# A change to a kernel

A Trainium2 kernel in raw Bass. Each change is traced through the code before it is run; then its result is given, and at the end why.

## The inputs

From the reference program:

~~~python
kernel_name = 'mk_flamingo_gated_d1_seqx_r4_9af99c'
~~~

The reference program's inputs, by name, type and shape:

~~~text
x: float32 [8, 256, 256]
ctx_1024: float32 [8, 120, 256]
g_xattn: float32 [1]
g_ffn: float32 [1]
L0_xattn_W: float32 [256, 256]
L0_xattn_b: float32 [256]
L0_ffn_expert_sel: float32 [64, 256]
L0_ffn_keys: float32 [64, 256, 128]
L0_ffn_values: float32 [64, 128, 256]
~~~

## The kernel

This version passes the check below. Parts that the changes do not touch are left out, as marked.

~~~python
from contextlib import ExitStack
import concourse.bass as bass
from concourse import mybir
from concourse.bass import ds
F32 = mybir.dt.float32
BF16 = mybir.dt.bfloat16
I32 = mybir.dt.int32
U32 = mybir.dt.uint32
ALU = mybir.AluOpType
ACT = mybir.ActivationFunctionType
AX = mybir.AxisListType
P = 128
EPS = 1e-5
TABLES = "natural_log_exp_and_others"
class At:
    def __init__(self, offset, register=None, step=0):
        self.offset, self.register, self.step = offset, register, step
    def __add__(self, n):
        return At(self.offset + n, self.register, self.step)
    def __sub__(self, n):
        return self + -n
    @property
    def value(self):
        return self.offset if self.register is None else self.register * self.step + self.offset
    def div(self, n):
        return At(self.offset // n, self.register, self.step // n)
    def mod(self, n):
        return self.offset % n
def after(engine, semaphore, count, each=1):
    if not isinstance(count, At):
        count = At(count)
    if count.register is None and count.offset <= 0:
        return
    engine.wait_ge(semaphore, count.value * each)
def flamingo_block(nc, x, ctx, g_xattn, g_ffn, w_q, b_q, expert_sel, keys, values, out):
    B, S, D = x.shape
    M = ctx.shape[1]
    E = expert_sel.shape[0]
    F = keys.shape[2]
    K = 4
    N = B * S
    C = D // P
    T = N // P
    TB = S // P
    MS = M + E
    OS = D + E
    W = D + 1
    Q = 4
    H = P // Q
    PITCH = P + N
    NOWHERE = float(1 << 20)
    FR = 2
    FE = 16
    RB = 5
    R = 10
    ALONE = 40
    MIXED = "eeqeeqeeeqeeqeeqe" * 2
    GROUPS = 2
    TILES = ALONE + len(MIXED)
    QUADS = MIXED.count("q")
    GE, GQ = (MIXED.count(kind) // GROUPS for kind in "eq")
    V = 2
    REST = 25
    RING = 3
    PAIRS = R // 2
    UNITS = N * K // H - Q * Q
    SPARE = Q * (QUADS + REST * V)
    PAIR = 2 * M
    PT = 2 * TB
    ADDED = (1, 3, 6, 8, 10, 13)
    LATE = 24
# ... lines 72 to 77 left out
    x_slots = nc.dram_tensor("x_slots", [E * PITCH, W], F32).ap()
    slot_blocks = x_slots.rearrange("(e b r) w -> e b (r w)", e=E, r=FR)
    y_rows = nc.dram_tensor("y_rows", [N * K, D], F32).ap()
    y_tiles = y_rows.rearrange("(t p k) d -> p t (k d)", p=P, k=K)
    with ExitStack() as stack:
        def sb(name, shape, dt=F32):
            return stack.enter_context(nc.sbuf_tensor(name, shape, dt))
        def sem(name):
            return stack.enter_context(nc.semaphore(name))
        bank = stack.enter_context(nc.psum_tensor("bank", [P, 8, 512], F32))
        keys_sb = sb("keys_sb", [P, E * C, F])
# ... lines 89 to 101 left out
        hidT = shared[:, 0:2 * RING * P].rearrange("p (u n) -> p u n", u=2 * RING)
# ... lines 103 to 110 left out
        result_at = by_place[:, 0:TILES + REST * V].bitcast(U32)
# ... lines 112 to 122 left out
        before = sb("before", [P, P], BF16)
# ... lines 124 to 164 left out
        alone_rows = sb("alone_rows", [1, ALONE], I32)
# ... lines 166 to 170 left out
        xg = rows[:, 0:R, :]
        y_sb = rows[:, R:2 * R, 0:D]
        xgT = xT
# ... lines 174 to 180 left out
        pSel, pBq = bank[:, 1, 256:256 + C * E], bank[:, 1, 0:C]
        def pT(i): return bank[:, i, :]
        def pH(i): return bank[:, (3, 6, 7)[i], 0:2 * P]
        def pY(i): return bank[:, 4 + i, :]
        def pSum(i): return bank[:, 6 + i, 0:D]
        end_ps, total_ps = bank[0:E, 5, 2 * UNITS:2 * UNITS + 1], bank[0:1, 5, 2 * UNITS + 4:2 * UNITS + 5]
# ... lines 187 to 202 left out
        p_R, p_picked, p_pos, p_row, p_rows = (sem(f"p_{n}") for n in ("R", "picked", "pos", "row", "rows"))
        scattered = [sem(f"scattered{i}") for i in range(RB)]
        padding_ok, padded, late_in = sem("padding_ok"), sem("padded"), sem("late_in")
        r_count, r_own, r_first, r_units, r_end, r_unit, r_block, r_table, gates_ok = (
            sem(n) for n in ("r_count", "r_own", "r_first", "r_units", "r_end", "r_unit", "r_block", "r_table",
                             "gates_ok"))
        xg_in = [sem(f"xg_in{i}") for i in range(PAIRS)]
        e_T, e_Tc, e_H, e_h, e_Y, e_y, e_at, e_keys, e_values = (
            sem(f"e_{n}") for n in ("T", "Tc", "H", "h", "Y", "y", "at", "keys", "values"))
        y_out = [sem(f"y_out{i}") for i in range(PAIRS)]
# ... lines 213 to 215 left out
        CONSTS = 11
        TABLE = 4
        block = stack.enter_context(nc.Block())
        def live(t):
            return 0 <= t < T
# ... lines 221 to 226 left out
        def unit_of_batch(b):
            return next(n for n, (first, last) in enumerate(units) if first <= b < last)
        def group_of_tile(t):
            return next(n for n, (first, last) in enumerate(groups) if first <= t < last)
        CONTEXT_T = {1: 1, 4: 2, 8: 3}
        CONTEXT_M = {0: 1, 2: 2, 5: 3, 9: 4}
        CONTEXT_BS = {1: 1, 3: 2, 6: 3, 10: 4}
        STAT_T = {1: 1, 3: 2, 6: 3, 10: 4}
        def ahead(t):
            return 0 <= t < 2
        def placed_in(s):
            return [t for t in (s - 3, s - 2) if live(t) and ahead(t) == (t == s - 2)]
        def kind_of(t):
            return "e" if t < ALONE else MIXED[t - ALONE] if t < TILES else "q"
        def expert_at(t):
            return sum(kind_of(s) == "e" for s in range(t))
        def quad_at(t):
            return sum(kind_of(s) == "q" for s in range(t))
        quad_tiles = [t for t in range(TILES) if kind_of(t) == "q"]
        def slots_in(p):
            def landed(pair):
                return sum(16 if kind_of(t) == "e" else 16 * Q for t in (2 * pair, 2 * pair + 1))
            return At(sum(landed(n) for n in range(p.mod(PAIRS), p.offset + 1, PAIRS)), p.register, 2 * 16 * Q)
        def rows_by(p):
            return min(2 * p + 1, p + 2, TILES // 2 - 1) + 1
        def hidden_by(p):
            return min(p + 1, TILES // 2 - 1) + 1
        def begun(by, p):
            return range(by(p - 1) if p else 0, by(p))
        def rest_used(eng):
            eng.wait_ge(r_table, TABLE)
            return nc.values_load_multi_w_load_instructions(
                used_i[0:1, 1:2], engines=[eng.engine], min_val=0, max_val=REST * V,
                skip_runtime_bounds_check_because="it follows from a sum over experts of ceil((count - P) / H)")[1][0]
        def block_experts(eng, quad, quads):
            experts = nc.values_load_multi_w_load_instructions(
                expert_of[0:1, ds((quad.value) * Q, Q * quads)], engines=[eng.engine], min_val=0, max_val=E - 1,
                skip_runtime_bounds_check_because="they are sums over one expert's number at most")[1]
            return [experts[Q * n:Q * n + Q] for n in range(quads)]
        def rest_turns(eng, turn, used):
            with eng.If(used > 0):
                with eng.Fori(0, REST // PAIRS) as i:
                    for n in range(PAIRS):
                        with eng.If(used > i * R + n * V):
                            turn(At(TILES // 2 + n, i, PAIRS), At(QUADS + n * V, i, R))
        @block.sync
        def _(sp):
            def context_in(n):
                b = slice(2 * n, 2 * n + 2)
                sp.dma_start(ctx_sb[:, b, 0:D], ctx[b].rearrange("b m d -> m b d")).then_inc(ctx_in[n], 16)
            def tokens_in(b):
                sp.dma_start(xs[:, TB * b:TB * (b + 1), :].rearrange("p s d -> p (s d)"),
                             x_batches[:, b, :]).then_inc(x_in[b], 16)
            context_in(0)
            tokens_in(0)
            sp.dma_start(wq_sb, w_q.rearrange("(c p) q -> p c q", p=P)).then_inc(wq_in, 16)
            tokens_in(1)
            for n in range(1, B // 2):
# ... lines 285 to 289 left out
            def weights(n):
                sp.dma_start(keys_sb[:, n * C:(n + 8) * C, :], k_src[:, n * C:(n + 8) * C, :]).then_inc(weights_in, 16)
                sp.dma_start(values_sb[:, n:n + 8, :], v_src[:, n:n + 8, :]).then_inc(weights_in, 16)
            for n in range(0, E - LATE, 8):
                weights(n)
            sp.wait_ge(padding_ok, 2)
            for e in range(0, E, FE):
                sp.dma_start(slot_blocks[e:e + FE, 0:P // FR, :].rearrange("e b w -> b e w"),
                             padding[P // 4:P - P // 4].rearrange("b (e w) -> b e w", e=1).broadcast_to([P // FR, FE, FR * W])
                             ).then_inc(padded, 16)
            def rows_at(table, count):
                return nc.values_load_multi_w_load_instructions(
                    table, engines=[sp.engine], min_val=0, max_val=E * PITCH - P,
                    skip_runtime_bounds_check_because="they are slots of the expert or the padding in front")[1]
            def buffer_free(p):
                after(sp, e_h, p - PAIRS + 1)
            def load_last(t, first):
                sp.dma_start(xg[:, t % R, :], x_slots[ds(first, P), :]).then_inc(xg_in[t % R // 2], 16)
            def load_blocks(t, firsts):
                for a, first in enumerate(firsts):
                    sp.dma_start(xg[a * H:(a + 1) * H, t % R, :], x_slots[ds(first, H), :]).then_inc(xg_in[t % R // 2], 16)
            def late_weights(n):
                if n % 3 == 0:
                    first = E - LATE + n // 3 * 4
                    sp.dma_start(keys_sb[:, first * C:(first + 4) * C, :], k_src[:, first * C:(first + 4) * C, :]
                                 ).then_inc(late_in, 16)
                else:
                    first = E - LATE + n // 3 * 4 + n % 3 * 2 - 2
                    sp.dma_start(values_sb[:, first:first + 2, :], v_src[:, first:first + 2, :]).then_inc(late_in, 16)
            def turn_alone(first):
                at_rows = rows_at(alone_rows[0:1, first:first + R], R)
                for u in range(R):
                    if u % 2 == 0:
                        buffer_free(At((first + u) // 2))
                    load_last(first + u, at_rows[u])
                    n = first + u - R
                    if n >= 0 and n % 3 < 2 and n // 3 * 2 + n % 3 < LATE // 4 * 3:
                        late_weights(n // 3 * 2 + n % 3)
            def group_mixed(n):
# ... lines 329 to 331 left out
                for t in range(ALONE + n * each, ALONE + (n + 1) * each):
# ... lines 333 to 337 left out
                    else:
                        load_blocks(t, at_rows[q:q + Q])
                        q += Q
            sp.wait_ge(r_first, 1)
            sp.wait_ge(padded, 16 * E // FE)
            sp.wait_ge(a_S, T)
            sp.wait_ge(a_O, T)
            for n in range(RB):
                sp.wait_ge(scattered[n], 16 * K * len(range(n, T, RB)))
            for first in range(0, ALONE, R):
                turn_alone(first)
            sp.wait_ge(r_first, 2)
            sp.wait_ge(r_table, 1)
            for n in range(GROUPS):
                group_mixed(n)
            used = rest_used(sp)
            def turn(p, quad):
                at_rows = rows_at(rest_rows[0:1, ds(((quad - QUADS).value) * Q, Q * V)], Q * V)
                buffer_free(p)
                for u in range(V):
                    load_blocks(p.offset * 2 + u, at_rows[Q * u:Q * u + Q])
            rest_turns(sp, turn, used)
            def written(p):
                sp.wait_ge(y_out[p % PAIRS], 2 * 16 * len(range(p % PAIRS, p + 1, PAIRS)))
            for p in range(TILES // 2 - PAIRS, TILES // 2):
                written(p)
            with sp.If(used > 0):
                for n in range(REST):
                    with sp.If(used > n * V):
                        written(TILES // 2 + n)
            sp.wait_ge(gates_ok, 1)
            for t in range(T):
                after(sp, yg_in[t % 4], t // 4, 16)
                sp.dma_start(yg[:, t, :], y_tiles[:, t, :]).then_inc(yg_in[t % 4], 16)
            sp.wait_ge(out_done, 16 * (B + 1))
        @block.gpsimd
        def _(pool):
            pool.memset(ident[:], 0.0).then_inc(ident_zero, 1)
            pool.wait_ge(ident_zero, 1)
            pool.affine_select(out=ident[:], in_=ident[:], compare_op=ALU.not_equal, fill=1.0, base=0,
                               pattern=[[-1, P]], channel_multiplier=1).then_inc(ident_ok, 1)
            pool.memset(eps_col[:], EPS).then_inc(consts_ok, 1)
            pool.memset(ones_bf[:], 1.0).then_inc(ones_ok, 1)
            def iota(out, pattern, base=0, channel_multiplier=0):
                return pool.iota(out, pattern=pattern, base=base, channel_multiplier=channel_multiplier,
                                 allow_small_or_imprecise_dtypes=True)
            iota(iota_f[:], [[1, UNITS]]).then_inc(consts_ok, 1)
            iota(region_bf[:, 0, :], [[N, E]]).then_inc(consts_ok, 1)
            iota(region_bf[:, 1, :], [[P, E]], base=P).then_inc(consts_ok, 1)
            pool.wait_ge(ones_ok, 1)
            pool.affine_select(out=before[:], in_=ones_bf[:], compare_op=ALU.is_gt, fill=0.0, base=0,
                               pattern=[[1, P]], channel_multiplier=-1).then_inc(consts_ok, 1)
# ... lines 390 to 400 left out
            for t in range(T):
                pool.wait_ge(p_rows, 2 * (t + 1))
                pool.wait_ge(p_pos, t + 1)
                for k in range(K):
                    pool.indirect_dma_start(
                        x_slots, bass.IndirectOffsetOnAxis(ap=pos_i[:, t * K + k:t * K + k + 1].bitcast(U32), axis=0),
                        rows[:, t % RB * K + k, :], None,
                        bounds_check=last_slot, oob_is_err=False).then_inc(scattered[t % RB], 16)
            def scatter_results(p):
                pool.wait_ge(e_y, p + 1)
                for t in (2 * p, 2 * p + 1):
                    pool.indirect_dma_start(
                        y_rows, bass.IndirectOffsetOnAxis(ap=result_at[:, t:t + 1], axis=0), y_sb[:, t % R, :], None,
                        bounds_check=last_result, oob_is_err=False).then_inc(y_out[p % PAIRS], 16)
            for p in range(TILES // 2):
                scatter_results(p)
# ... lines 417 to 421 left out
        def _(pe):
            def context_T(n):
                pe.wait_ge(ctx_in[n], 16)
                after(pe, c_Mc, n + 1 if n else 0)
                after(pe, c_B, n + 1 if n else 0)
                for c in range(C):
                    for b in range(2):
                        mm = pe.transpose(ctx_ps[:, c * PAIR + b * M:c * PAIR + (b + 1) * M],
                                          ctx_sb[:, 2 * n + b, c * P:(c + 1) * P], ident[0:M, 0:M])
                mm.then_inc(c_T, 1)
            def context_M(n):
                first, last = units[n]
                pe.wait_ge(c_Tc, first // 2 + 1)
                after(pe, c_Mc, n)
                at, width = first % 2 * M, (last - first) * M
                for cq in range(C):
                    for c in range(C):
                        mm = pe.matmul(ctx_ps[:, cq * PAIR + at:cq * PAIR + at + width],
                                       wq_sb[:, c, cq * P:(cq + 1) * P],
                                       ctxT[:, c, at:at + width], start=c == 0, stop=c == C - 1)
                mm.then_inc(c_M, 1)
            def context_B(n):
                first, last = units[n]
                pe.wait_ge(c_Tc, first // 2 + 1)
                after(pe, c_Bc, n)
                after(pe, c_Sc, n)
                at, width = first % 2 * M, (last - first) * M
                for c in range(C):
                    mm = pe.matmul(pBias[:, 0:width], col_sb[:, c, :], ctxT[:, c, at:at + width],
                                   start=c == 0, stop=c == C - 1)
                mm.then_inc(c_B, 1)
            def context_S(n):
                first, last = units[n]
                pe.wait_ge(c_Tc, first // 2 + 1)
                for b in range(first, last):
                    at = b % 2 * M
                    for c in range(C):
                        mm = pe.matmul(pCS[:, (b - first) * E:(b - first + 1) * E], ctxT[:, c, at:at + M],
                                       m_sb[:, c, 0, M:MS], start=c == 0, stop=c == C - 1)
                mm.then_inc(c_S, 1)
            def x_T(t):
                pe.wait_ge(x_in[t // TB], 16)
                after(pe, a_Tc, t)
                for c in range(C):
                    mm = pe.transpose(pX[:, c * P:(c + 1) * P], xs[:, t, c * P:(c + 1) * P], ident[:])
                mm.then_inc(a_T, 1)
            def stat_T(n):
                pe.wait_ge(a_std, n + 1)
                after(pe, a_stc, n)
                first, last = groups[n]
                for t in range(first, last):
                    mm = pe.transpose(pStat[:, (t - first) * P:(t - first + 1) * P], mv1[:, t, :], ident[:])
                mm.then_inc(a_st, 1)
            def choices(t, mask):
                for k in range(K):
                    mm = pe.matmul(rank_ps, mask[:], chosen[:, t % 4, k, :], start=False, stop=False,
                                   skip_group_check=True)
                return mm
# ... lines 480 to 499 left out
            def ranks(t):
                pe.wait_ge(b_hot, t + 1)
                after(pe, p_picked, t)
                if t == 0:
                    for n in range(2):
                        pe.matmul(rank_ps, ones_bf[0:1, :], region_bf[:, n, :], start=n == 0, stop=False,
                                  skip_group_check=True)
                else:
                    choices(t - 1, from_)
                choices(t, before).then_inc(p_R, 1)
# ... lines 510 to 524 left out
            def attended(t):
                b = t // TB
                pe.wait_ge(a_PTc, t + 1)
                pe.wait_ge(c_Sc, unit_of_batch(b) + 1)
                after(pe, a_x2, t)
                after(pe, b_u, t)
                pe.matmul(pO, probsT[:, t % 2, :], ctx_sb[:, b, :], start=True, stop=True).then_inc(a_O, 1)
# ... lines 532 to 570 left out
            pe.matmul(lead_ps, lead[:], unit_of[:], start=True, stop=True).then_inc(r_block, 1)
            pe.matmul(expert_ps, expert_col[:], unit_of[:], start=True, stop=True).then_inc(r_block, 1)
            pe.wait_ge(weights_in, 16 * 2 * (E - LATE) // 8)
            def slots_T(p, ring):
                after(pe, xg_in[p.mod(PAIRS)], slots_in(p))
                for u in range(2):
                    for c in range(C):
                        mm = pe.transpose(pT(ring)[:, u * D + c * P:u * D + (c + 1) * P],
                                          xg[:, 2 * p.mod(PAIRS) + u, c * P:(c + 1) * P], ident[:])
                mm.then_inc(e_T, 1)
            def hidden(u, ring, expert):
                for c in range(C):
                    mm = pe.matmul(pH(ring)[:, u * P:(u + 1) * P], keys_sb[:, expert * C + c, :],
                                   xgT[:, 2 * ring + u, c * P:(c + 1) * P], start=c == 0, stop=c == C - 1)
                return mm
            def hidden_quad(u, ring, quad):
                after(pe, e_keys, quad + 1, Q)
                for a in range(Q):
                    for c in range(C):
                        at = c * P + a * H
                        mm = pe.matmul(pH(ring)[:, u * P + a * H:u * P + (a + 1) * H],
                                       keys_now[quad.mod(2)][:, a, c * F:(c + 1) * F],
                                       xgT[:, 2 * ring + u, at:at + H], start=c == 0, stop=c == C - 1)
                return mm
            def result(u, ring, bank_of, expert):
                return pe.matmul(pY(bank_of)[:, u * D:(u + 1) * D], hidT[:, 2 * ring + u, :], values_sb[:, expert, :],
                                 start=True, stop=True)
            def result_quad(u, ring, bank_of, quad):
                after(pe, e_values, quad + 1, Q)
                for a in range(Q):
                    mm = pe.matmul(pY(bank_of)[a * H:(a + 1) * H, u * D:(u + 1) * D],
                                   hidT[:, 2 * ring + u, a * H:(a + 1) * H], values_now[:, quad.mod(2), a, :],
                                   start=True, stop=True, tile_position=(0, a * H))
                return mm
            pe.wait_ge(c_Mc, len(units))
            for n in range(8):
                pe.matmul(bank[:, 7, 0:D], ident[:], values_sb[:, 0, :], start=True, stop=True)
            pe.wait_ge(r_table, TABLE)
            for p in range(TILES // 2):
                for n in begun(rows_by, p):
                    slots_T(At(n), n % RING)
                for n in begun(hidden_by, p):
                    if n == ALONE // 2:
                        pe.wait_ge(late_in, 16 * 3 * LATE // 4)
                    pe.wait_ge(e_Tc, n + 1)
                    for u in range(2):
                        t = 2 * n + u
                        mm = (hidden(u, n % RING, expert_at(t)) if kind_of(t) == "e" else
                              hidden_quad(u, n % RING, At(quad_at(t))))
                    mm.then_inc(e_H, 1)
                pe.wait_ge(e_h, p + 1)
                after(pe, e_y, p - 1)
                for u in range(2):
                    t = 2 * p + u
                    mm = (result(u, p % RING, p % 2, expert_at(t)) if kind_of(t) == "e" else
                          result_quad(u, p % RING, p % 2, At(quad_at(t))))
                mm.then_inc(e_Y, 1)
            used = rest_used(pe)
            def turn(p, quad):
                slots_T(p, 0)
                after(pe, e_Tc, p + 1)
                for u in range(V):
                    mm = hidden_quad(u, 0, quad + u)
                mm.then_inc(e_H, 1)
                after(pe, e_h, p + 1)
                for u in range(V):
                    mm = result_quad(u, 0, 0, quad + u)
                mm.then_inc(e_Y, 1)
            rest_turns(pe, turn, used)
            pe.transpose(bank[0:M, 0, 0:P], ident[:, 0:M], ident[:]).then_inc(experts_done, 1)
            for n, t in enumerate(ADDED + (T - 1,)):
# ... lines 642 to 651 left out
        def _(act):
# ... lines 653 to 657 left out
            def context_T(n):
                act.wait_ge(c_T, n + 1)
                after(act, c_B, n + 1 if n else 0)
                after(act, c_S, n + 1 if n else 0)
                act.copy(ctxT.rearrange("p c m -> p (c m)"), ctx_ps).then_inc(c_Tc, 1)
            def context_M(n):
                first, last = units[n]
                act.wait_ge(c_M, n + 1)
                act.copy(m_sb[:, :, first:last, 0:M],
                         ctx_ps.rearrange("p (c b m) -> p c b m", c=C, b=2)[:, :, first % 2:first % 2 + last - first, :]
                         ).then_inc(c_Mc, 1)
            def context_B(n):
                first, last = units[n]
                act.wait_ge(c_B, n + 1)
                after(act, c_S, n + 1 if n else 0)
                act.copy(bias_sb[:, first * M:last * M], pBias[:, 0:(last - first) * M]).then_inc(c_Bc, 1)
            def context_S(n):
                first, last = units[n]
                act.wait_ge(c_S, n + 1)
                act.copy(ctx_sb[:, first:last, D:OS],
                         pCS.rearrange("p (b e) -> p b e", b=2)[:, 0:last - first, :]).then_inc(c_Sc, 1)
            def deviation(n):
                first, last = groups[n]
                act.wait_ge(a_var, last)
                act.activation(ln1[:, first:last], mv1[:, first:last, 1], ACT.Ln, bias=eps_col[:]).then_inc(a_ln, 1)
                act.wait_ge(a_ln, n + 1)
                act.activation(mv1[:, first:last, 1], ln1[:, first:last], ACT.Exp, scale=0.5).then_inc(a_std, 1)
            def stat_T(n):
                first, last = groups[n]
                act.wait_ge(a_st, n + 1)
                after(act, a_S, last - 2 * PT)
                at = first % (2 * PT)
                act.copy(statT[:, at:at + last - first, :].rearrange("p t n -> p (t n)"),
                         pStat[:, 0:(last - first) * P]).then_inc(a_stc, 1)
            def x_T(t):
                act.wait_ge(a_T, t + 1)
                after(act, a_S, t - 1)
                act.copy(xT[:, t % 2, :], pX).then_inc(a_Tc, 1)
# ... lines 696 to 710 left out
            def chances(t):
                act.wait_ge(b_u, t + 1)
                act.wait_ge(b_rstd, t + 1)
                after(act, b_score, t - 1)
                act.activation(odds[:, t % 2, :], logit[:, t % 2, :], ACT.Exp, scale=rstd2[:, t:t + 1]).then_inc(b_odds, 1)
                act.wait_ge(b_odds, t + 1)
                after(act, b_at, t - 1)
                act.activation(score[:, t % 2, :], odds[:, t % 2, :], ACT.Copy, bias=-1.0, scale=-1.0).then_inc(b_score, 1)
            def row_copies(t):
                n = t % RB * K
                act.wait_ge(p_row, t + 1)
                act.copy(rows[:, n:n + K, D:W],
                         result_row[:, t * K:(t + 1) * K].rearrange("p (k a) -> p k a", a=1)).then_inc(p_rows, 1)
                act.copy(rows[:, n + 1:n + K, 0:D],
                         rows[:, n:n + 1, 0:D].broadcast_to([P, K - 1, D])).then_inc(p_rows, 1)
            def deviation_behind(t):
                act.wait_ge(b_var, t + 1)
                act.activation(ln2[:, t:t + 1], mv2[:, t, 1:2], ACT.Ln, bias=eps_col[:]).then_inc(b_ln, 1)
                act.wait_ge(b_ln, t + 1)
                act.activation(rstd2[:, t:t + 1], ln2[:, t:t + 1], ACT.Exp, scale=-0.5).then_inc(b_rstd, 1)
            for s in range(T + 3):
# ... lines 732 to 756 left out
                if live(t):
# ... lines 758 to 761 left out
                    after(act, b_u, t - 1)
                    act.copy(own_dot[:, t % 2, :], pS[:, M:MS]).then_inc(b_own, 1)
                if live(s + 1):
                    x_T(s + 1)
# ... lines 766 to 773 left out
                t = s - 1
                if live(t) and not ahead(t):
                    deviation_behind(t)
            def rows_out(p, ring):
                after(act, e_T, p + 1)
                act.copy(xgT[:, 2 * ring:2 * ring + 2, :].rearrange("p u d -> p (u d)"), pT(ring)).then_inc(e_Tc, 1)
            def results_out(p, bank_of):
                after(act, e_Y, p + 1)
                after(act, y_out[p.mod(PAIRS)], p.div(PAIRS), 2 * 16)
                n = 2 * p.mod(PAIRS)
                act.copy(y_sb[:, n:n + 2, :], pY(bank_of).rearrange("p (u d) -> p u d", u=2)).then_inc(e_y, 1)
            for p in range(TILES // 2):
                for n in begun(rows_by, p):
                    rows_out(At(n), n % RING)
                results_out(At(p), p % 2)
            used = rest_used(act)
            def turn(p, quad):
                rows_out(p, 0)
                results_out(p, 0)
            rest_turns(act, turn, used)
            for b in range(B):
                for t in range(TB * b, TB * (b + 1)):
                    if t in ADDED:
                        act.wait_ge(y_sum, ADDED.index(t) + 1)
                        act.copy(xs[:, t, :], pSum(ADDED.index(t) % 2)).then_inc(y_added, 1)
                    if t == T - 1:
                        act.wait_ge(y_sum, len(ADDED) + 1)
                        act.copy(xs[:, t, D // 2:D], pSum(len(ADDED) % 2)[:, D // 2:D]).then_inc(y_added, 1)
                for part in ([slice(0, TB)] if b < B - 1 else [slice(0, 1), slice(1, TB)]):
                    tiles = range(TB * b + part.start, TB * b + part.stop)
                    for t in tiles:
# ... lines 805 to 808 left out
                        if t == T - 1:
                            act.wait_ge(y_added, len(ADDED) + 1)
                    act.dma_start(out_tiles[:, b, part, :], xs[:, tiles.start:tiles.stop, :]).then_inc(out_done, 16)
        @block.vector
        def _(dve):
            def stats_of_x(t):
                if t % TB == 0:
                    dve.wait_ge(x_in[t // TB], 16)
                dve.bn_stats(stats1[:, t, :], xs[:, t, :]).then_inc(a_stats, 1)
                dve.wait_ge(a_stats, t + 1)
                dve.bn_aggr(mv1[:, t, :], stats1[:, t, :]).then_inc(a_var, 1)
            def rstd_of_x(n):
                first, last = groups[n]
                dve.wait_ge(a_std, n + 1)
                dve.reciprocal(rstd1[:, first:last], mv1[:, first:last, 1]).then_inc(a_rstd, 1)
# ... lines 824 to 846 left out
            def picks(t):
                dve.wait_ge(p_R, t + 1)
                dve.tensor_tensor(picked[:, t % 2, :, :], chosen[:, t % 4, :, :],
                                  rank_ps.rearrange("p (a e) -> p a e", a=1).broadcast_to([P, K, E]),
                                  ALU.mult).then_inc(p_picked, 1)
            def places(t):
                dve.wait_ge(p_picked, t + 1)
                with nc.allow_low_precision(reason="one row number and zeros, added in float32 and exact"):
                    dve.tensor_reduce(pos_i[:, t * K:(t + 1) * K], picked[:, t % 2, :, :], AX.X, ALU.add).then_inc(p_pos, 1)
            def highest(t):
                group = group_of_tile(t)
                if t == groups[group][0]:
                    if t > 0:
                        rstd_of_x(group)
                    dve.wait_ge(a_rstd, group + 1)
                dve.wait_ge(a_S, t + 1)
                dve.tensor_reduce(top_dot[:, t:t + 1], pS[:, 0:M], AX.X, ALU.max, negate=True).then_inc(a_dot, 1)
                dve.wait_ge(a_dot, t + 1)
                dve.tensor_scalar(neg_max[:, t:t + 1], top_dot[:, t:t + 1], rstd1[:, t:t + 1], None,
                                  ALU.mult).then_inc(a_max, 1)
# ... lines 867 to 879 left out
            def best(t):
                dve.wait_ge(b_score, t + 1)
                dve.max(top[:, t, :], score[:, t % 2, :]).then_inc(b_top, 1)
            def best_at(t):
                dve.wait_ge(b_top, t + 1)
                dve.max_index(top_at[:, t % 2, :], top[:, t, :], score[:, t % 2, :]).then_inc(b_at, 1)
            def choose(t):
                dve.wait_ge(b_at, t + 1)
                after(dve, p_R, t - 2)
                dve.tensor_tensor(chosen[:, t % 4, :, :],
                                  iota_f[:, 0:E].rearrange("p (a e) -> p a e", a=1).broadcast_to([P, K, E]),
                                  top_at[:, t % 2, 0:K].rearrange("p (k a) -> p k a", a=1).broadcast_to([P, K, E]),
                                  ALU.is_equal).then_inc(b_hot, 1)
            def row(t):
                n = t % RB * K
                dve.wait_ge(b_rstd, t + 1)
                after(dve, scattered[t % RB], t // RB, 16 * K)
                dve.tensor_scalar(rows[:, n, 0:D], xs[:, t, :], mv2[:, t, 0:1], rstd2[:, t:t + 1],
                                  ALU.subtract, ALU.mult).then_inc(p_row, 1)
# ... lines 899 to 943 left out
            def own(*instructions):
                for ins in instructions:
                    ins.then_inc(r_own, 1)
                counted[0] += len(instructions)
                dve.wait_ge(r_own, counted[0])
            dve.wait_ge(r_count, 1)
            dve.tensor_scalar(alone_rows[:], rank_ps[0:1, 0:ALONE], float(-P), None, ALU.add).then_inc(r_first, 1)
            dve.tensor_scalar(mixed_rows[:, :, 0:GE], rank_ps[0:1, ALONE:E].rearrange("p (n u) -> p n u", u=GE),
                              float(-P), None, ALU.add).then_inc(r_first, 1)
            own(dve.tensor_tensor(on_diag[:], rank_ps[0:E, :], ident[0:E, 0:E], ALU.mult))
            own(dve.tensor_reduce(end_at[:], on_diag[:], AX.X, ALU.add))
# ... lines 955 to 970 left out
            dve.tensor_scalar(mixed_rows[:, :, GE:], row_f[:, 0:Q * QUADS].rearrange("p (n a) -> p n a", a=Q * GQ), 0.0,
                              None, ALU.max).then_inc(r_table, 1)
            dve.tensor_scalar(rest_rows[:, 0:UNITS - Q * QUADS], row_f[:, Q * QUADS:UNITS], 0.0, None,
                              ALU.max).then_inc(r_table, 1)
            dve.tensor_copy(expert_of[:, 0:UNITS], expert_ps).then_inc(r_table, 1)
            own(dve.tensor_scalar(used_i[:, 0:1], turns_i[:, 0:1], Q.bit_length() - 1, None, ALU.logical_shift_right))
            dve.tensor_scalar(used_i[:, 1:2], used_i[:, 0:1], float(-QUADS), 0.0, ALU.add, ALU.max).then_inc(r_table, 1)
            own(dve.reciprocal(gate, top[:, :, 0:K]),
                dve.tensor_scalar(gate_neg[:], gate_tanh[:, 1:2], -1.0, None, ALU.mult))
            def relu(p, ring):
                after(dve, e_H, p + 1)
                dve.tensor_scalar(hidT[:, 2 * ring:2 * ring + 2, :].rearrange("p u n -> p (u n)"), pH(ring), 0.0, None,
                                  ALU.max).then_inc(e_h, 1)
            def keep_places(p):
                after(dve, xg_in[p.mod(PAIRS)], slots_in(p))
                n = 2 * p.mod(PAIRS)
                dve.tensor_copy(result_at[:, ds(p.value * 2, 2)].rearrange("p (u a) -> p u a", a=1),
                                xg[:, n:n + 2, D:W]).then_inc(e_at, 1)
            def keys_out(quad, experts):
                for a, expert in enumerate(experts):
                    dve.tensor_copy(keys_now[quad.mod(2)][:, a, :],
                                    keys_sb[:, ds(expert * C, C), :].rearrange("p c f -> p (c f)")).then_inc(e_keys, 1)
            def values_out(quad, experts):
                for a, expert in enumerate(experts):
                    dve.tensor_copy(values_now[:, quad.mod(2), a, :],
                                    values_sb[:, ds(expert, 1), :].rearrange("p a n -> p (a n)")).then_inc(e_values, 1)
            experts = []
            for p in range(TILES // 2):
                for n in range(GROUPS):
                    if p == quad_tiles[n * GQ] // 2 - 4:
                        if n == 0:
                            dve.wait_ge(weights_in, 16 * 2 * (E - LATE) // 8)
                            dve.wait_ge(late_in, 16 * 3 * LATE // 4)
                            dve.wait_ge(r_table, TABLE)
                        experts += block_experts(dve, At(n * GQ), GQ)
                for n in begun(rows_by, p):
                    keep_places(At(n))
                for n in begun(hidden_by, p):
                    relu(At(n), n % RING)
                for quad, t in enumerate(quad_tiles):
                    if t // 2 == p + 4:
                        keys_out(At(quad), experts[quad])
                    if t // 2 == p + 2:
                        if quad >= 2:
                            dve.wait_ge(e_Y, quad_tiles[quad - 2] // 2 + 1)
                        values_out(At(quad), experts[quad])
            used = rest_used(dve)
            def turn(p, quad):
                experts = block_experts(dve, quad, V)
                keep_places(p)
                for u in range(V):
                    keys_out(quad + u, experts[u])
                after(dve, e_Y, p)
                for u in range(V):
                    values_out(quad + u, experts[u])
                relu(p, 0)
            rest_turns(dve, turn, used)
            dve.tensor_scalar(gate, gate, gate_neg[:, 0:1], None, ALU.mult).then_inc(gates_ok, 1)
            dve.wait_ge(gates_ok, 1)
            dve.wait_ge(experts_done, 1)
# ... lines 1031 to 1034 left out
            def combine(parts):
                n = mixed[0]
                for k in range(K):
                    for u, (t, at) in enumerate(parts):
                        after(dve, y_mixed, n + len(parts) * (k - 1) + u + 1)
                        dve.scalar_tensor_tensor(
                            out=xs[:, t, at], in0=yg[:, t, k * D + at.start:k * D + at.stop],
                            scalar=gate[:, t, k:k + 1], in1=xs[:, t, at], op0=ALU.mult, op1=ALU.add).then_inc(y_mixed, 1)
                mixed[0] = n + len(parts) * K
# ... lines 1044 to 1052 left out
_INS = ["x", "ctx_1024", "g_xattn", "g_ffn", "L0_xattn_W", "L0_xattn_b", "L0_ffn_expert_sel",
        "L0_ffn_keys", "L0_ffn_values"]
def kernel(**inputs):
# ... lines 1056 to 1060 left out
    for name in _INS:
        a = np.ascontiguousarray(inputs[name])
        arrays[f"in_{name}"] = a
        args.append(nc.dram_tensor(f"in_{name}", a.shape, mybir.dt.from_np(a.dtype), kind="ExternalInput").ap())
    out = nc.dram_tensor("out", arrays["in_x"].shape, F32, kind="ExternalOutput").ap()
# ... lines 1066 to 1068 left out
~~~

## The check

Each version is built for the chip and then run in the instruction-level simulator with its race detector on. The run must end, and the outputs must be finite and agree with the reference within bounds. A version can fail by a data race, a semaphore race, a deadlock, NaN or inf, wrong values, a read of memory that it has not written, or a refusal by the build. The simulator fills memory that was never written with NaN and refuses most reads of bytes that still belong to an earlier tile. The race detector takes semaphore waits and drains, with what follows from them, as order. Queue order serves between TensorE's matmuls and transposes, except in the row-tile case below; on another engine it does not order a compute instruction's write after an earlier compute instruction's read, whatever the distance. It also counts as data races, when nothing orders them, two engines on one PSUM bank and 32-partition quadrant, reads included; two matmuls from different row tiles of one tiling mode into one bank and quadrant; and two Pool instructions in which different Q7 cores both read or both write the same 16 partitions, the cores being counted from each operand's start partition. A wait on an engine's compute instruction covers its earlier compute instructions. Most reads of SBUF or PSUM bytes last written under another tensor's name are refused, padding included.

## Change 1, to the kernel above

~~~diff
--- before.py
+++ after.py
@@ -206,7 +206,7 @@
         r_count, r_own, r_first, r_units, r_end, r_unit, r_block, r_table, gates_ok = (
             sem(n) for n in ("r_count", "r_own", "r_first", "r_units", "r_end", "r_unit", "r_block", "r_table",
                              "gates_ok"))
-        xg_in = [sem(f"xg_in{i}") for i in range(PAIRS)]
+        xg_in, first_in = [sem(f"xg_in{i}") for i in range(PAIRS)], sem("first_in")
         e_T, e_Tc, e_H, e_h, e_Y, e_y, e_at, e_keys, e_values = (
             sem(f"e_{n}") for n in ("T", "Tc", "H", "h", "Y", "y", "at", "keys", "values"))
         y_out = [sem(f"y_out{i}") for i in range(PAIRS)]
@@ -245,14 +245,18 @@
         quad_tiles = [t for t in range(TILES) if kind_of(t) == "q"]
         def slots_in(p):
             def landed(pair):
-                return sum(16 if kind_of(t) == "e" else 16 * Q for t in (2 * pair, 2 * pair + 1))
+                return sum(16 if kind_of(t) == "e" else 16 * Q for t in (2 * pair, 2 * pair + 1) if t)
             return At(sum(landed(n) for n in range(p.mod(PAIRS), p.offset + 1, PAIRS)), p.register, 2 * 16 * Q)
         def rows_by(p):
-            return min(2 * p + 1, p + 2, TILES // 2 - 1) + 1
+            return min(2 * p + 2, p + 3, TILES // 2) if p >= 0 else 1
         def hidden_by(p):
-            return min(p + 1, TILES // 2 - 1) + 1
+            return min(p + 1 + (p > 1), TILES // 2)
+        def parts_of(p):
+            return [slice(0, 1), slice(1, 2)] if p == 0 else [slice(0, 2)]
+        def place_of(part, ring, last=RING - 1):
+            return last if part.start else ring
         def begun(by, p):
-            return range(by(p - 1) if p else 0, by(p))
+            return range(by(p - 1) if p or by is rows_by else 0, by(p))
         def rest_used(eng):
             eng.wait_ge(r_table, TABLE)
             return nc.values_load_multi_w_load_instructions(
@@ -302,9 +306,9 @@
                     table, engines=[sp.engine], min_val=0, max_val=E * PITCH - P,
                     skip_runtime_bounds_check_because="they are slots of the expert or the padding in front")[1]
             def buffer_free(p):
-                after(sp, e_h, p - PAIRS + 1)
+                after(sp, e_h, p - PAIRS + 1, 2)
             def load_last(t, first):
-                sp.dma_start(xg[:, t % R, :], x_slots[ds(first, P), :]).then_inc(xg_in[t % R // 2], 16)
+                sp.dma_start(xg[:, t % R, :], x_slots[ds(first, P), :]).then_inc(xg_in[t % R // 2] if t else first_in, 16)
             def load_blocks(t, firsts):
                 for a, first in enumerate(firsts):
                     sp.dma_start(xg[a * H:(a + 1) * H, t % R, :], x_slots[ds(first, H), :]).then_inc(xg_in[t % R // 2], 16)
@@ -316,8 +320,8 @@
                 else:
                     first = E - LATE + n // 3 * 4 + n % 3 * 2 - 2
                     sp.dma_start(values_sb[:, first:first + 2, :], v_src[:, first:first + 2, :]).then_inc(late_in, 16)
-            def turn_alone(first):
-                at_rows = rows_at(alone_rows[0:1, first:first + R], R)
+            def turn_alone(first, at_rows=None):
+                at_rows = at_rows or rows_at(alone_rows[0:1, first:first + R], R)
                 for u in range(R):
                     if u % 2 == 0:
                         buffer_free(At((first + u) // 2))
@@ -342,9 +346,11 @@
             sp.wait_ge(padded, 16 * E // FE)
             sp.wait_ge(a_S, T)
             sp.wait_ge(a_O, T)
+            first_rows = rows_at(alone_rows[0:1, 0:R], R)
             for n in range(RB):
                 sp.wait_ge(scattered[n], 16 * K * len(range(n, T, RB)))
-            for first in range(0, ALONE, R):
+            turn_alone(0, first_rows)
+            for first in range(R, ALONE, R):
                 turn_alone(first)
             sp.wait_ge(r_first, 2)
             sp.wait_ge(r_table, 1)
@@ -407,8 +413,9 @@
                         rows[:, t % RB * K + k, :], None,
                         bounds_check=last_slot, oob_is_err=False).then_inc(scattered[t % RB], 16)
             def scatter_results(p):
-                pool.wait_ge(e_y, p + 1)
                 for t in (2 * p, 2 * p + 1):
+                    if p == 0 or t % 2 == 0:
+                        pool.wait_ge(e_y, t + 1 if p == 0 else 2 * (p + 1))
                     pool.indirect_dma_start(
                         y_rows, bass.IndirectOffsetOnAxis(ap=result_at[:, t:t + 1], axis=0), y_sb[:, t % R, :], None,
                         bounds_check=last_result, oob_is_err=False).then_inc(y_out[p % PAIRS], 16)
@@ -571,16 +578,19 @@
             pe.matmul(lead_ps, lead[:], unit_of[:], start=True, stop=True).then_inc(r_block, 1)
             pe.matmul(expert_ps, expert_col[:], unit_of[:], start=True, stop=True).then_inc(r_block, 1)
             pe.wait_ge(weights_in, 16 * 2 * (E - LATE) // 8)
-            def slots_T(p, ring):
-                after(pe, xg_in[p.mod(PAIRS)], slots_in(p))
-                for u in range(2):
+            def slots_T(p, ring, part=slice(0, 2)):
+                if part.start == 0 and part.stop == 1:
+                    pe.wait_ge(first_in, 16)
+                else:
+                    after(pe, xg_in[p.mod(PAIRS)], slots_in(p))
+                for u in range(part.start, part.stop):
                     for c in range(C):
-                        mm = pe.transpose(pT(ring)[:, u * D + c * P:u * D + (c + 1) * P],
+                        mm = pe.transpose(pT(place_of(part, ring))[:, u * D + c * P:u * D + (c + 1) * P],
                                           xg[:, 2 * p.mod(PAIRS) + u, c * P:(c + 1) * P], ident[:])
-                mm.then_inc(e_T, 1)
-            def hidden(u, ring, expert):
+                mm.then_inc(e_T, part.stop - part.start)
+            def hidden(u, ring, expert, place):
                 for c in range(C):
-                    mm = pe.matmul(pH(ring)[:, u * P:(u + 1) * P], keys_sb[:, expert * C + c, :],
+                    mm = pe.matmul(pH(place)[:, u * P:(u + 1) * P], keys_sb[:, expert * C + c, :],
                                    xgT[:, 2 * ring + u, c * P:(c + 1) * P], start=c == 0, stop=c == C - 1)
                 return mm
             def hidden_quad(u, ring, quad):
@@ -606,36 +616,44 @@
             for n in range(8):
                 pe.matmul(bank[:, 7, 0:D], ident[:], values_sb[:, 0, :], start=True, stop=True)
             pe.wait_ge(r_table, TABLE)
+            def hidden_rows(n, part):
+                if n == ALONE // 2:
+                    pe.wait_ge(late_in, 16 * 3 * LATE // 4)
+                pe.wait_ge(e_Tc, 2 * n + part.stop)
+                for u in range(part.start, part.stop):
+                    t = 2 * n + u
+                    mm = (hidden(u, n % RING, expert_at(t), place_of(part, n % RING)) if kind_of(t) == "e" else
+                          hidden_quad(u, n % RING, At(quad_at(t))))
+                mm.then_inc(e_H, part.stop - part.start)
+            def results(p, part):
+                pe.wait_ge(e_h, 2 * p + part.stop)
+                after(pe, e_y, 2 * (p - 1) if p > 1 else 2 * p)
+                for u in range(part.start, part.stop):
+                    t = 2 * p + u
+                    mm = (result(u, p % RING, place_of(part, p % 2, 1), expert_at(t)) if kind_of(t) == "e" else
+                          result_quad(u, p % RING, p % 2, At(quad_at(t))))
+                mm.then_inc(e_Y, part.stop - part.start)
+            for part in parts_of(0):
+                slots_T(At(0), 0, part)
             for p in range(TILES // 2):
+                for n in begun(hidden_by, p):
+                    for part in parts_of(n):
+                        hidden_rows(n, part)
                 for n in begun(rows_by, p):
                     slots_T(At(n), n % RING)
-                for n in begun(hidden_by, p):
-                    if n == ALONE // 2:
-                        pe.wait_ge(late_in, 16 * 3 * LATE // 4)
-                    pe.wait_ge(e_Tc, n + 1)
-                    for u in range(2):
-                        t = 2 * n + u
-                        mm = (hidden(u, n % RING, expert_at(t)) if kind_of(t) == "e" else
-                              hidden_quad(u, n % RING, At(quad_at(t))))
-                    mm.then_inc(e_H, 1)
-                pe.wait_ge(e_h, p + 1)
-                after(pe, e_y, p - 1)
-                for u in range(2):
-                    t = 2 * p + u
-                    mm = (result(u, p % RING, p % 2, expert_at(t)) if kind_of(t) == "e" else
-                          result_quad(u, p % RING, p % 2, At(quad_at(t))))
-                mm.then_inc(e_Y, 1)
+                for part in parts_of(p):
+                    results(p, part)
             used = rest_used(pe)
             def turn(p, quad):
                 slots_T(p, 0)
-                after(pe, e_Tc, p + 1)
+                after(pe, e_Tc, p + 1, 2)
                 for u in range(V):
                     mm = hidden_quad(u, 0, quad + u)
-                mm.then_inc(e_H, 1)
-                after(pe, e_h, p + 1)
+                mm.then_inc(e_H, 2)
+                after(pe, e_h, p + 1, 2)
                 for u in range(V):
                     mm = result_quad(u, 0, 0, quad + u)
-                mm.then_inc(e_Y, 1)
+                mm.then_inc(e_Y, 2)
             rest_turns(pe, turn, used)
             pe.transpose(bank[0:M, 0, 0:P], ident[:, 0:M], ident[:]).then_inc(experts_done, 1)
             for n, t in enumerate(ADDED + (T - 1,)):
@@ -774,18 +792,30 @@
                 t = s - 1
                 if live(t) and not ahead(t):
                     deviation_behind(t)
-            def rows_out(p, ring):
-                after(act, e_T, p + 1)
-                act.copy(xgT[:, 2 * ring:2 * ring + 2, :].rearrange("p u d -> p (u d)"), pT(ring)).then_inc(e_Tc, 1)
-            def results_out(p, bank_of):
-                after(act, e_Y, p + 1)
+            def rows_out(p, ring, part=slice(0, 2)):
+                if part.stop == 1:
+                    act.wait_ge(e_T, 1)
+                else:
+                    after(act, e_T, p + 1, 2)
+                act.copy(xgT[:, 2 * ring + part.start:2 * ring + part.stop, :].rearrange("p u d -> p (u d)"),
+                         pT(place_of(part, ring))[:, part.start * D:part.stop * D]).then_inc(e_Tc, part.stop - part.start)
+            def results_out(p, bank_of, part=slice(0, 2)):
+                if part.stop == 1:
+                    act.wait_ge(e_Y, 1)
+                else:
+                    after(act, e_Y, p + 1, 2)
                 after(act, y_out[p.mod(PAIRS)], p.div(PAIRS), 2 * 16)
                 n = 2 * p.mod(PAIRS)
-                act.copy(y_sb[:, n:n + 2, :], pY(bank_of).rearrange("p (u d) -> p u d", u=2)).then_inc(e_y, 1)
+                act.copy(y_sb[:, n + part.start:n + part.stop, :],
+                         pY(place_of(part, bank_of, 1))[:, part.start * D:part.stop * D].rearrange("p (u d) -> p u d", d=D)
+                         ).then_inc(e_y, part.stop - part.start)
+            for part in parts_of(0):
+                rows_out(At(0), 0, part)
             for p in range(TILES // 2):
                 for n in begun(rows_by, p):
                     rows_out(At(n), n % RING)
-                results_out(At(p), p % 2)
+                for part in parts_of(p):
+                    results_out(At(p), p % 2, part)
             used = rest_used(act)
             def turn(p, quad):
                 rows_out(p, 0)
@@ -977,15 +1007,22 @@
             dve.tensor_scalar(used_i[:, 1:2], used_i[:, 0:1], float(-QUADS), 0.0, ALU.add, ALU.max).then_inc(r_table, 1)
             own(dve.reciprocal(gate, top[:, :, 0:K]),
                 dve.tensor_scalar(gate_neg[:], gate_tanh[:, 1:2], -1.0, None, ALU.mult))
-            def relu(p, ring):
-                after(dve, e_H, p + 1)
-                dve.tensor_scalar(hidT[:, 2 * ring:2 * ring + 2, :].rearrange("p u n -> p (u n)"), pH(ring), 0.0, None,
-                                  ALU.max).then_inc(e_h, 1)
-            def keep_places(p):
-                after(dve, xg_in[p.mod(PAIRS)], slots_in(p))
-                n = 2 * p.mod(PAIRS)
-                dve.tensor_copy(result_at[:, ds(p.value * 2, 2)].rearrange("p (u a) -> p u a", a=1),
-                                xg[:, n:n + 2, D:W]).then_inc(e_at, 1)
+            def relu(p, ring, part=slice(0, 2)):
+                if part.stop == 1:
+                    dve.wait_ge(e_H, 1)
+                else:
+                    after(dve, e_H, p + 1, 2)
+                dve.tensor_scalar(hidT[:, 2 * ring + part.start:2 * ring + part.stop, :].rearrange("p u n -> p (u n)"),
+                                  pH(place_of(part, ring))[:, part.start * P:part.stop * P], 0.0, None,
+                                  ALU.max).then_inc(e_h, part.stop - part.start)
+            def keep_places(p, part=slice(0, 2)):
+                if part.stop == 1:
+                    dve.wait_ge(first_in, 16)
+                else:
+                    after(dve, xg_in[p.mod(PAIRS)], slots_in(p))
+                n, each = 2 * p.mod(PAIRS) + part.start, part.stop - part.start
+                dve.tensor_copy(result_at[:, ds(p.value * 2 + part.start, each)].rearrange("p (u a) -> p u a", a=1),
+                                xg[:, n:n + each, D:W]).then_inc(e_at, each)
             def keys_out(quad, experts):
                 for a, expert in enumerate(experts):
                     dve.tensor_copy(keys_now[quad.mod(2)][:, a, :],
@@ -1003,16 +1040,19 @@
                             dve.wait_ge(late_in, 16 * 3 * LATE // 4)
                             dve.wait_ge(r_table, TABLE)
                         experts += block_experts(dve, At(n * GQ), GQ)
+                for n in begun(hidden_by, p):
+                    for part in parts_of(n):
+                        if n == 0:
+                            keep_places(At(0), part)
+                        relu(At(n), n % RING, part)
                 for n in begun(rows_by, p):
                     keep_places(At(n))
-                for n in begun(hidden_by, p):
-                    relu(At(n), n % RING)
                 for quad, t in enumerate(quad_tiles):
                     if t // 2 == p + 4:
                         keys_out(At(quad), experts[quad])
                     if t // 2 == p + 2:
                         if quad >= 2:
-                            dve.wait_ge(e_Y, quad_tiles[quad - 2] // 2 + 1)
+                            dve.wait_ge(e_Y, quad_tiles[quad - 2] // 2 * 2 + 2)
                         values_out(At(quad), experts[quad])
             used = rest_used(dve)
             def turn(p, quad):
@@ -1020,7 +1060,7 @@
                 keep_places(p)
                 for u in range(V):
                     keys_out(quad + u, experts[u])
-                after(dve, e_Y, p)
+                after(dve, e_Y, p, 2)
                 for u in range(V):
                     values_out(quad + u, experts[u])
                 relu(p, 0)
~~~

### Trace

1. The hunks in order.
 - `first_in`: one new semaphore.
 - `landed` leaves out t=0; `rows_by` and `hidden_by` are rewritten; `parts_of`, `place_of` and a new `begun` appear.
 - `buffer_free` waits `e_h` doubled; `load_last` sends t=0 to `first_in`.
 - `turn_alone` accepts preloaded registers; `first_rows` is loaded before the `scattered` waits.
 - `scatter_results` waits `e_y` in tile units, per tile for pair 0.
 - PE: `slots_T`, `hidden`, `hidden_rows`, `results` are split for pair 0; hidden now precedes slots_T in a trip; increments become 2 per pair.
 - ACT: `rows_out` and `results_out` take a part.
 - DVE: `relu` and `keep_places` take a part; relu precedes keep_places; the `e_Y` waits are doubled.

2. Schedules. `E` is 40+24=64, `TILES`=74, so 37 pairs. `rows_by(-1)`=1, then 2, 4, 5, 6; the begun lists are p=0:[1], p=1:[2,3], p=2:[4], p:[p+2], and p=35, 36: none. Pair 0 comes before the loop. `hidden_by` gives 1, 2, 4, 5, ...; the lists are [0], [1], [2,3], [4], then [p+1], and at p=36 none. Each pair occurs once on every engine, since all three use the same functions. DVE calls `keep_places(At(0), part)` once per part under `if n == 0`.

3. Counts for pair 0. `e_T`: 1 and 1, and ACT waits 1, then `after(act, e_T, p + 1, 2)`=2. `e_Tc`: PE waits `2 * n + part.stop`=1, then 2. `e_H`: DVE waits 1, then 2. `e_h`: PE waits 1, then 2. `e_Y`: ACT waits 1, then 2. `e_y`: Pool waits `t + 1`=1, then 2. For pair 20 each wait is 42 and each count is 42 after it. In the rest turns p+1 times 2 matches increments of 2. All agree.

4. Increments of 2 on compute instructions: `mm.then_inc(e_T, part.stop - part.start)`. The Trainium skill's overview lists compute semaphores as incremented by 1. Is 2 refused? That line does not describe a refusal, and `then_inc` carries a count. This is unprinted builder behaviour, so it stays a residual risk and not a finding.

5. `first_in` and `xg_in[0]`. Tile 0's load adds 16 to `first_in`, tile 1's adds 16 to `xg_in[0]`. `slots_in(0)` is 16, and for pair 5 is 16+32=48. Could t=10 raise `xg_in[0]` before the wait for 16 is met? Its load follows `after(sp, e_h, p - PAIRS + 1, 2)`: e_h>=2, which is relu of part 1. That DVE instruction follows DVE's own wait on `xg_in[0]` and follows `e_H`, hence PE's wait. Closed. t=10 is truthy, so it goes to `xg_in[0]` as counted.

6. Reuse of xg. Loads for pair p need relu of pair p-5. DVE's keep_places(n) comes before relu(n): for n=0 inside the same part loop; n=1 at trip 0 against trip 1; n=3 at trip 1 against 2; n=4 at trip 2 against 3. PE's transposes precede the matmul that raises `e_H`. Both readers are covered.

7. Transpose banks. `pT` is bank 0, 1 or 2. Part 0 of pair 0 uses bank 0, columns 0:D; part 1 uses bank 2, columns D:2D (`place_of` returns 2). ACT reads the same bank and columns, so no unwritten half is read. slots_T(1) uses bank 1. slots_T(2) writes bank 2 at p=1, after hidden(1) waited `e_Tc`>=4, which covers ACT's part-1 copy. slots_T(3) into bank 0 has the same cover. slots_T(p+2) later follows a wait of 2(p+1)+2, beyond the older pair p-1.

8. Bank 2 is now written earlier than before. Might ACT or DVE still be reading attention data there? Part of the attention allocation is unprinted. PE first waits `r_table`, after DVE's earlier work, and then `first_in`. SP issued that load after waiting all `scattered`; each scatter waited `p_rows`, so ACT's row copies through tile T-1 and its earlier work are done, and `a_S`, `a_O` are at T. What may follow on ACT in the printed code is SBUF statistics. Closed on the printed lines.

9. xgT slots: rows_out(0, part 1) writes slot 1 and hidden reads `2 * ring + u`=1; only the PSUM place differs. rows_out(p+2) overwrites pair p-1's slot, and its `e_T` comes from PE after hidden(p-1). For p=1, pair 3 overwrites pair 0, whose hidden ran at trip 0.

10. Hidden banks: pH is 3, 6, 7. Pair 0 uses 3 and 7, pair 1 uses 6, pair 2 uses 7, pair 3 uses 3, pair 4 uses 6. At p=2, hidden(2) needs relu(0, part 1) finished: results(0, part 1) waited `e_h`>=2. hidden(4) at p=3 follows results(1), which waited 4. DVE reads bank 3 while PE writes bank 7, so no same-bank pair. hidT of pair n replaces pair n-3; results(n-3) precede hidden(n) on PE, and relu waits on that hidden.

11. Result banks: pair 0 uses 4 and 5, pair 1 uses 5. Could results(1) overwrite part 1? `2 * (p - 1) if p > 1 else 2 * p` gives e_y>=2 at p=1, so both ACT copies are done. p=2 waits 2, p=3 waits 4: the last user of each bank. y_sb slots 0 and 1 are separate; pair 5 waits `y_out[0]`>=32.

12. Cycle check. p=1: PE waits e_Tc 4, from ACT's rows_out(1) in trip 0, fed by slots_T(1) of PE's trip 0. ACT then does results_out(0), needing `e_Y` from results(0), which needs relu(0). DVE gives relu(0) before keep_places(1). p=2: hidden(3) needs e_Tc 8, given in ACT's trip 1 before results_out(1), which needs nothing later from PE. Middle: at p=17 DVE waits late weights (last at n=25, t=35, pair 17, needing e_h>=26); e_h is already 36. PE's `late_in` wait remains at hidden(20), trip 19. No cycle.

13. Quad buffers. Quad pairs are 21, 22, 24, 26, 27, 29, 31, 33, 34, 36. keys_out for pair p+4 overwrites a quad at pair p+1 or earlier, and relu(p+1) precedes it. values_out for pair 24 at p=22 waits e_Y>=44, results(21); PE reaches that with relu(22) issued at DVE trip 21. Closed.

14. Rest turns. result_quad writes bank 4 after static pair 36 used it; PE's `after(pe, e_Tc, p + 1, 2)` waits ACT's rows_out(37), behind results_out(36). The printed SP counts of `y_out` are unchanged. Pool's rest branch is unprinted and not guessed at.

15. Result places: keep_places(0, part) precedes the matching relu, then PE, ACT's `e_y`, and Pool. Shapes are [P,1,1] on both sides. `first_rows` reads `alone_rows` after `r_first`>=1, which its writer raises. The part copies are [P,D] or [P,1,D] from PSUM by ACT, or [P,128] by DVE: legal.

16. Weighing. No fault was found. The riskiest new access is part 1's transpose into bank 2 and its result into bank 5. The first closes by the `scattered`/`first_in` chain and the `e_Tc` wait before slots_T(2), the second by the `e_y`>=2 wait before results(1). The increment of 2 and the unprinted Pool lines remain as uncertainty. The forecast is a pass.

Verdict before the run: it passes the check (chance of passing: 82 in 100).

### Result

The version passed the check. It also gave the right result on a Trainium2 chip.

## Why change 1 passed

A near version failed with a data race:

~~~text
PsumBankConflict: PSUM bank conflict (core 0): Activation READ(bank) and the earlier PE WRITE(bank) both use PSUM bank 0, partitions 0-31, and nothing orders them: the earlier instruction is PE instruction #347 and engine Activation is only synchronized with PE instructions through #345.
Prior Instruction I-2505 :  PE Matmult out=[dt.float32@bank_set+384:[[4096, 128], [1, 128]]] in=[dt.float32@ident_set:[[128, 128], [1, 128]], dt.float32@rows_set+385:[[5140, 128], [1, 128]]] start_tensor_calc=True stop_tensor_calc=True is_transpose=True tile_size=(128, 128) tile_position=(0, 0)  update:S[e_T]++1
[cut]
~~~

From that version to this one (the hunks that bear on the fault; 3 others are left out):

~~~diff
--- before.py
+++ after.py
@@ -254,4 +254,6 @@
         def parts_of(p):
             return [slice(0, 1), slice(1, 2)] if p == 0 else [slice(0, 2)]
+        def place_of(part, ring, last=RING - 1):
+            return last if part.start else ring
         def begun(by, p):
             return range(by(p - 1) if p or by is rows_by else 0, by(p))
@@ -584,10 +586,10 @@
                 for u in range(part.start, part.stop):
                     for c in range(C):
-                        mm = pe.transpose(pT(ring)[:, u * D + c * P:u * D + (c + 1) * P],
+                        mm = pe.transpose(pT(place_of(part, ring))[:, u * D + c * P:u * D + (c + 1) * P],
                                           xg[:, 2 * p.mod(PAIRS) + u, c * P:(c + 1) * P], ident[:])
                 mm.then_inc(e_T, part.stop - part.start)
-            def hidden(u, ring, expert):
+            def hidden(u, ring, expert, place):
                 for c in range(C):
-                    mm = pe.matmul(pH(ring)[:, u * P:(u + 1) * P], keys_sb[:, expert * C + c, :],
+                    mm = pe.matmul(pH(place)[:, u * P:(u + 1) * P], keys_sb[:, expert * C + c, :],
                                    xgT[:, 2 * ring + u, c * P:(c + 1) * P], start=c == 0, stop=c == C - 1)
                 return mm
@@ -797,5 +799,5 @@
                     after(act, e_T, p + 1, 2)
                 act.copy(xgT[:, 2 * ring + part.start:2 * ring + part.stop, :].rearrange("p u d -> p (u d)"),
-                         pT(ring)[:, part.start * D:part.stop * D]).then_inc(e_Tc, part.stop - part.start)
+                         pT(place_of(part, ring))[:, part.start * D:part.stop * D]).then_inc(e_Tc, part.stop - part.start)
             def results_out(p, bank_of, part=slice(0, 2)):
                 if part.stop == 1:
~~~

The easiest place to break was the split of pair 0. `mm.then_inc(e_T, part.stop - part.start)` lets ACT begin its part-0 copy after `act.wait_ge(e_T, 1)`, while PE may go on transposing part 1, since PE waits only on `xg_in[0]` there.

The check states the rule that decides this: two engines on one PSUM bank and 32-partition quadrant, reads included, need an order, even at different columns. The Trainium skill's PSUM page says the same of the chip.

In the near version both parts used `pT(ring)`, bank 0. The message names ACT reading bank 0 against PE #347 writing at offset 384. Its input offset 385 is the second tile's second block, 257 + 128. ACT was ordered only through #345, likely the last transpose of part 0.

`return last if part.start else ring` now sends part 1 to bank 2, in the transposes and in `rows_out` alike, so the pair no longer shares a bank. Bank 2 is reused by `slots_T(2)`, which follows `hidden_rows(1)` and its wait for `e_Tc` at 4; that covers both part copies.

The simulator pass shows the order held there; the separate chip run gave the right result.

The trace in hindsight. Step 7 decided it: part 0 in bank 0, part 1 in bank 2, with bank 2 refilled only after `e_Tc` reaches 4. Recounting the schedules, the semaphore totals (48 for pair 5, 26 for the late load, 44 for the first reused quad) and the bank lists gives the same numbers.



The build accepting the kernel settles step 4's doubt about increments of 2. Step 8 rests partly on the unprinted attention allocation and step 14 on Pool's unprinted rest branch. The passing run found no fault in what it executed; whether the rest turns ran is not shown.

To carry over. When a paired PSUM stage is split so that one half is drained while TensorE writes the other, check that the halves lie in different banks, since separate columns of one bank do not suffice. Then check that the borrowed bank's next writer waits for the half's drain.
